# A change to a kernel

A Trainium2 kernel in Tile for eight cores. Each change is traced through the code before it is run; then its result is given, and at the end why.

## The inputs

From the reference program:

~~~python
kernel_name = 'mk_early_fusion_d1_tok_img1024_r4_fcc297'
~~~

The reference program's inputs, by name, type and shape, before any split over the cores:

~~~text
x: bfloat16 [32, 96, 96, 3]
txt: bfloat16 [32, 77, 256]
L0_tok_W: bfloat16 [256, 768]
L0_tok_b: bfloat16 [256]
L0_attn_Wq: bfloat16 [256, 256]
L0_attn_Wk: bfloat16 [256, 256]
L0_attn_Wv: bfloat16 [256, 256]
L0_attn_Wo: bfloat16 [256, 256]
L0_ffn_phi_w: bfloat16 [2048, 256]
L0_ffn_phi_b: bfloat16 [2048]
L0_ffn_expert_w: bfloat16 [64, 256, 256]
L0_ffn_expert_b: bfloat16 [64, 256]
~~~

## The kernel

This version passes the check below. Parts that the changes do not touch are left out, as marked.

~~~python
import numpy as np
import ml_dtypes
import concourse.bass as bass
import concourse.tile as tile
from concourse import mybir
from concourse.kernels.custom_comms.operand import get_peer_info
from concourse.libnrt import PhysicalAddress
from concourse.replica_groups import logical_to_physical_core_id
BF = mybir.dt.bfloat16
F32 = mybir.dt.float32
ACTF = mybir.ActivationFunctionType
ALU = mybir.AluOpType
AX = mybir.AxisListType
GROUPS = [list(range(8))]
CORES = ("core_a", "core_b", "hbm")
NB = 4
T = 113
NP = 36
C = 256
NH = 16
DH = 16
NE = 64
PS = 32
NS = NE * PS
SKEW = 0.0
ORDER = """
0N 13D 7N 4N 1N 6N 14P 9D 10P 5N 3N 12D 2N 17P 59D 19P 16A 33P 20D 11A 27P 31P 18A 28A 29P 21P 34D 32D 35P 30A
15A 23A 8N 24P 22A 44D 36A 39D 25D 132P 45A 26D 40A 46D 125A 47P 41D 42P 49D 48A 43D 54D 133D 50A 134G 74P 51D
60P 128A 75P 61P 55A 52P 68P 76A 56D 62A 53D 78D 77D 64D 82P 57P 63D 79D 58A 69P 83P 70A 116P 84A 65D 81D 80D
126A 72D 66D 88P 71D 96P 85D 86D 89P 110P 135G 67D 90A 87D 102P 73D 120P 103P 91D 97P 92D 111P 104A 112A 106D
117A 146P 147D 144P 37P 98A 118P 119A 145D 150P 93D 121A 151D 148P 142P 38A 149D 187P 114D 188D 127A 124A 122P
# ... lines 32 to 46 left out
FILL = 0.14
COLD = 0.22
def input_shard_spec():
    return {
        "x": (CORES, None, None, None),
        "txt": (CORES, None, None),
        "L0_ffn_expert_w": (CORES, None, None),
        "L0_ffn_expert_b": (CORES, None),
    }
def _constants():
    bf = ml_dtypes.bfloat16
    ident = np.eye(128, dtype=np.float32)
    rot = np.zeros((128, 128), np.float32)
    for i in range(64):
        rot[2 * i + 1, 2 * i] = -1.0
        rot[2 * i, 2 * i + 1] = 1.0
    sel = (np.arange(128)[:, None] % 32 == np.arange(128)[None, :] % 32).astype(np.float32)
    inv = 1.0 / 10000.0 ** (np.arange(0, DH, 2, dtype=np.float32) / DH)
    freqs = np.arange(T, dtype=np.float32)[:, None] * inv[None, :]
    cos = np.repeat(np.cos(freqs), 2, axis=1).T
    sin = np.repeat(np.sin(freqs), 2, axis=1).T
    cos = np.tile(cos, (8, 1))
    sin = np.tile(sin, (8, 1))
    mask = np.zeros((128, 2), np.float32)
    mask[:, 0] = (np.arange(128) // 16) % 2 == 0
    mask[:, 1] = (np.arange(128) // 16) % 2 == 1
    return np.concatenate([ident, rot, sel, cos, sin, mask], axis=1).astype(bf)
class Plan:
    def __init__(self, banks):
        self.ops = []
        self.banks = banks
    def op(self, name, eng, fn, deps=(), take=0, give=0, bias=0.0):
        self.ops.append(dict(name=name, eng=eng, fn=fn, deps=[d for d in deps if d], take=take, give=give))
        return name
    @staticmethod
    def lag(src, dst):
        if src == dst:
            return {"DVE": 0.13, "ACT": 0.13, "PE": 0.05}.get(src, 0.0)
        if dst == "DQ":
            return 0.6
        if src == "DQ":
            return 0.85
        if src == "NET" or dst == "NET":
            return 0.0
        if src == "PE" or dst == "PE":
            return 0.21
        return 0.15
# ... lines 94 to 123 left out
def route(arm, src, dst):
    base = arm.logical - arm.logical % 8
    phys = [logical_to_physical_core_id(base + r, arm.node_id_4) for r in (src, dst)]
    pa = [PhysicalAddress.from_phys(p, node_id=arm.node_id_4) for p in phys]
    return get_peer_info(pa[0], pa[1])
def kernel(tc, ins, outs):
# ... lines 130 to 137 left out
    with contextlib.ExitStack() as es:
        wp = es.enter_context(tc.sbuf_pool(name="wts", bufs=1))
        wk = es.enter_context(tc.sbuf_pool(name="wk", bufs=4))
        wb = es.enter_context(tc.sbuf_pool(name="wb", bufs=2))
        pb = es.enter_context(tc.psum_pool(name="pb", bufs=8))
        def gb():
            return pb.tile([128, 512], F32, name="ps", tag="b")
        def gp(shape, dt=F32):
            return pb.tile(shape, dt, name="ps", tag="b")
        nc.scalar.preload_act_table_set("natural_log_exp_and_others")
        def sb(name, shape, dt=BF):
            return wp.tile(shape, dt, name=name)
        mats = sb("mats", [128, 3 * 128 + 2 * T + 2])
        mask = sb("mask", [128, 2], F32)
# ... lines 152 to 156 left out
        phr = sb("phr", [128, 16, 256])
# ... lines 158 to 171 left out
        ident = mats[:, 0:128]
# ... lines 173 to 189 left out
        x2 = sb("x2", [T, NB, C + 1])
# ... lines 191 to 197 left out
        R = {}
        P = Plan(7)
        nop = lambda e: None
        def copier(e, o, i):
            if e == "DVE":
                nc.vector.tensor_copy(o, i)
            else:
                nc.scalar.copy(o, i)
# ... lines 206 to 209 left out
        def f_tw(half):
            def fn(e):
                ps = gp([96, 4, 256], BF)
                R["tw", half] = ps
                for q in range(4):
                    for o in range(2):
                        k0 = (half * 4 + q) * 96
                        nc.tensor.transpose(ps[:, q, o * 128:(o + 1) * 128], tw[:, o, k0:k0 + 96], ident)
            return fn
        def f_twe(half):
            return lambda e: copier(e, twT[:, half * 4:half * 4 + 4, :], R["tw", half][:])
        def f_xs(t):
            return lambda e: nc.vector.tensor_copy(xs2[:, t].rearrange("p n (l k) -> p l n k", l=2), xr[:, t].rearrange("p (l n k) -> p l n k", l=2, n=6))
        def f_xt(t):
            def fn(e):
                ps = gp([96, 6, 96], BF)
                R["xt", t] = ps
                for n2 in range(6):
                    nc.tensor.transpose(ps[:, n2, :], xs2[:, t, n2], ident[0:96, 0:96])
            return fn
        def f_xte(t, b):
            def fn(e):
                dst = xT[:, t, :, b * 64:b * 64 + 36].rearrange("p q (n m) -> p n m q", m=6)
                src = R["xt", t][:].rearrange("p m (b n q) -> p b n m q", b=2, n=6)[:, b]
                copier(e, dst, src)
            return fn
        def f_emb(t):
            def fn(e):
                ps = gp([128, 256])
                R["emb", t] = ps
                nc.tensor.matmul(ps[0:100, :], ones[0:1, 0:100], tb[:], start=True, stop=False)
                for q in range(8):
                    nc.tensor.matmul(ps[0:100, :], xT[:, t, q, 0:100], twT[:, q, :], start=False, stop=(q == 7))
            return fn
        def f_embe(t, b):
            return lambda e: copier(e, hbf[0:NP, 2 * t + b, :], R["emb", t][b * 64:b * 64 + 36, :])
# ... lines 246 to 258 left out
        def f_wr(wi, ih):
            def fn(e):
                ps = gp([128, 2, 256])
                R["wr", wi, ih] = ps
                for oh in range(2):
                    nc.tensor.matmul(ps[:, oh, :], wraw[:, wi, oh, ih * 128:(ih + 1) * 128], mats[:, 0:256], start=True, stop=True)
            return fn
        def f_wre(wi, ih):
            return lambda e: copier(e, wT[:, ih, 2 * wi:2 * wi + 2, :].rearrange("p r (o c) -> p o r c", o=2), R["wr", wi, ih][:].rearrange("p o (r c) -> p o r c", r=2))
        def f_wt(wi):
            def fn(e):
                ps = gp([128, 2, 256], BF)
                R["wt", wi] = ps
                for ih in range(2):
                    for oh in range(2):
                        nc.tensor.transpose(ps[:, ih, oh * 128:(oh + 1) * 128], wraw[:, wi, oh, ih * 128:(ih + 1) * 128], ident)
            return fn
        def f_wte(wi):
            return lambda e: copier(e, wT[:, :, 2 + wi, :], R["wt", wi][:])
        for wi in range(2):
# ... lines 279 to 281 left out
        for wi in range(2, 4):
# ... lines 283 to 286 left out
        def norm1(b):
            def s(e):
                R["st1", b] = wk.tile([T, 6], F32, name="st1")
                R["mv1", b] = wk.tile([T, 2], F32, name="mv1")
                nc.vector.bn_stats(R["st1", b][:], hbf[:, b, :])
                nc.vector.bn_aggr(R["mv1", b][:], R["st1", b][:])
            def l(e):
                R["rs1", b] = wk.tile([T, 1], F32, name="rs1")
                nc.scalar.activation(R["rs1", b][:], R["mv1", b][:, 1:2], ACTF.Ln, bias=epsc[0:T, :])
                nc.scalar.activation(R["rs1", b][:], R["rs1", b][:], ACTF.Exp, scale=-0.5)
            def n(e):
                nc.vector.tensor_scalar(xln[:, b, :], hbf[:, b, :], R["mv1", b][:, 0:1], R["rs1", b][:], ALU.subtract, ALU.mult)
            def tp(e):
                ps = gp([128, 2, T + 1], BF)
                R["lt", b] = ps
                for k in range(2):
                    nc.tensor.transpose(ps[:, k, 0:T], xln[:, b, k * 128:(k + 1) * 128], ident[0:T, 0:T])
# ... lines 304 to 310 left out
        qm = sb("qm", [128, 2, 2, NB, T])
# ... lines 312 to 314 left out
        P.op("mask", {"DVE": 0.1}, lambda e: nc.vector.tensor_copy(mask[:], mats[:, 384 + 2 * T:386 + 2 * T]), ["mats"])
        def qk(m, wi, h):
            w = slice(2 * h, 2 * h + 2)
            def mm(rr):
                def fn(e):
                    if rr == 0:
                        R["qk", m, wi, h] = gb()
                    pq = R["qk", m, wi, h]
                    for k in range(2):
                        nc.tensor.matmul(pq[:, rr * 256:rr * 256 + 226], wT[:, k, 2 * wi + rr, m * 128:(m + 1) * 128], xlT[:, k, w].rearrange("p b t -> p (b t)"), start=(k == 0), stop=(k == 1))
                return fn
            def half(rr):
                return R["qk", m, wi, h][:, rr * 256:rr * 256 + 226].rearrange("p (b t) -> p b t", b=2)
            def tcp(e):
                R["tc", m, wi, h] = wp.tile([128, 2, 2, T], BF, name="tc%d%d%d" % (m, wi, h))
                nc.scalar.copy(R["tc", m, wi, h][:].rearrange("p r b t -> p r (b t)"), R["qk", m, wi, h][:].rearrange("p (r c) -> p r c", r=2)[:, :, 0:226])
            def tm(rr):
                def fn(e):
                    tcx = R["tc", m, wi, h]
                    nc.vector.tensor_tensor(tcx[:, rr], tcx[:, rr], (sinb if rr else cosb), ALU.mult)
                return fn
            def add(e):
                tcx = R["tc", m, wi, h]
                if wi == 0:
                    R["tq", m, h] = wk.tile([128, 2, T], BF, name="tq")
                nc.vector.tensor_tensor(kT[:, m, w] if wi else R["tq", m, h][:], tcx[:, 0], tcx[:, 1], ALU.add)
            def msk(par):
                def fn(e):
                    if e == "ACT":
                        nc.scalar.mul(qm[:, m, par, w], R["tq", m, h][:], mask[:, par:par + 1])
                    else:
                        nc.vector.tensor_scalar(qm[:, m, par, w], R["tq", m, h][:], mask[:, par:par + 1], None, ALU.mult)
                return fn
            bias = SKEW * (NB - 2 * h)
            for rr in range(2):
                P.op(("qk", m, wi, rr, h), {"PE": 0.24}, mm(rr), [("wre", wi, 0), ("wre", wi, 1)] + [("lte", b) for b in (2 * h, 2 * h + 1)] + [("qk", m, wi, 0, h) if rr else None], take=1 - rr, bias=bias)
            P.op(("tc", m, wi, h), {"ACT": 0.43}, tcp, [("qk", m, wi, 1, h)], give=1, bias=bias)
            for rr in range(2):
                P.op(("tm", m, wi, rr, h), {"DVE": 0.19}, tm(rr), [("tc", m, wi, h)], bias=bias)
            P.op(("add", m, wi, h), {"DVE": 0.19}, add, [("tm", m, wi, 0, h), ("tm", m, wi, 1, h)], bias=bias)
            if wi == 0:
                for par in range(2):
                    P.op(("qm", m, par, h), {"DVE": 0.19}, msk(par), [("add", m, wi, h), "mask"], bias=bias)
        for h in range(2):
            for m in range(2):
                for wi in range(2):
                    qk(m, wi, h)
        def vmm(b):
            def fn(e):
                ps = gp([T, 256])
                R["v", b] = ps
                for k in range(2):
                    nc.tensor.matmul(ps[:], xlT[:, k, b, :], wT[:, k, 4, :], start=(k == 0), stop=(k == 1))
            return fn
        def vev(b):
            return lambda e: copier(e, va[:, b, :, 0:DH], R["v", b][:].rearrange("p (h d) -> p h d", h=NH))
        for b in range(NB):
            P.op(("v", b), {"PE": 0.25}, vmm(b), [("lte", b), ("wte", 2)], take=1)
            P.op(("ve", b), {"ACT": 0.27, "DVE": 0.34}, vev(b), [("v", b)], give=1)
        sq = sb("sq", [128, 20], F32)
        junk = sb("junk", [128, 1024])
        lsc = sb("lsc", [128, 1], F32)
        bad = sb("bad", [128, 1])
        flag = sb("flag", [1, 1], mybir.dt.int32)
        phf = phr[:].rearrange("p t d -> p (t d)")
        def f_sq(i):
            def fn(e):
                nc.scalar.activation(junk[:], phf[:, i * 1024:(i + 1) * 1024], ACTF.Square, scale=16.0 / 60.0, accum_out=sq[:, i:i + 1])
            return fn
        def f_sqb(e):
            nc.scalar.activation(sq[:, 4:20], R["pb"][:], ACTF.Square, scale=1.0 / 20.0)
        def f_bad(e):
            m = wk.tile([128, 1], F32, name="sqm")
            nc.vector.tensor_reduce(m[:], sq[:], AX.X, ALU.max)
            nc.vector.tensor_scalar(bad[:], m[:], 1.0, None, ALU.is_gt)
        def f_cnt(e):
            R["cnt"] = gp([128, 1])
            nc.tensor.matmul(R["cnt"][:], onesq[:], bad[:], start=True, stop=True)
        def f_lsc(e):
            nc.vector.tensor_scalar(lsc[:], R["cnt"][:], 0.5, None, ALU.is_lt)
            nc.vector.tensor_scalar(flag[:], R["cnt"][0:1, :], 0.5, None, ALU.is_gt)
        for i in range(4):
            P.op(("sq", i), {"ACT": 1.05}, f_sq(i), ["phr"])
        P.op("sqb", {"ACT": 0.2}, f_sqb, ["pb"], give=0.5)
        P.op("bad", {"DVE": 0.3}, f_bad, [("sq", i) for i in range(4)] + ["sqb"])
        P.op("cnt", {"PE": 0.1}, f_cnt, ["bad"], take=1)
        P.op("lsc", {"DVE": 0.2}, f_lsc, ["cnt"], give=1)
        ph2 = sb("ph2", [128, 16, 257])
        phT = sb("phT", [128, 2, NS])
        def f_pbe(e):
            nc.vector.tensor_copy(ph2[:, :, 256], R["pb"][:])
        def f_pb(e):
            R["pb"] = gp([128, 16], BF)
            nc.tensor.transpose(R["pb"][:], pbr[:], ident[0:16, 0:16])
        def f_ph(t):
            sl = slice(t * 8, t * 8 + 8)
            return lambda e: nc.gpsimd.tensor_tensor(ph2[:, sl, 0:256], phr[:, sl, :], phr[:, sl, 128:129].broadcast_to([128, 8, 256]), ALU.subtract)
        P.op("pb", {"PE": 0.1}, f_pb, ["phr"], take=1)
        P.op("pbe", {"DVE": 0.1}, f_pbe, ["pb"], give=0.5)
        for t in range(2):
            P.op(("ph", t), {"POOL": 3.6}, f_ph(t), ["phr"])
        def f_pt(k, g):
            def fn(e):
                ps = gp([128, 1024], BF)
                R["pt", k, g] = ps
                for t in range(8):
                    nc.tensor.transpose(ps[:, t * 128:(t + 1) * 128], ph2[:, g * 8 + t, k * 129:k * 129 + 128], ident)
            return fn
        def f_pte(k, g):
            return lambda e: copier(e, phT[:, k, g * 1024:(g + 1) * 1024], R["pt", k, g][:])
        for k in range(2):
            for g in range(2):
                P.op(("pt", k, g), {"PE": 0.54}, f_pt(k, g), [("ph", g), "pbe"], take=1)
                P.op(("pte", k, g), {"DVE": 0.6, "ACT": 0.9}, f_pte(k, g), [("pt", k, g)], give=1)
        h2 = sb("h2", [T, NB, C], F32)
        x2T = sb("x2T", [128, 2, NB, T])
        D = sb("D", [T, NB, 8, PS, 8])
        rsA = sb("rsA", [T, NB, NH], F32)
        CT = sb("CT", [128, NB, 16, T])
        xsE = phr[:].rearrange("p t d -> p (t d)").rearrange("p (j u d) -> p j u d", j=8, u=2)
        xgE = ph2[:].rearrange("p t d -> p (t d)")[:, 0:4096].rearrange("p (j f) -> p j f", j=8)
        xs = [sb("xs%d" % u, [128, 8, 256]) for u in range(2)]
        xg = [sb("xg%d" % u, [128, 8, 256]) for u in range(2)]
        XT = sb("XT", [128, 2, 2, 128])
        xc = sb("xc", [128, 2, 256], F32)
        mv3 = sb("mv3", [128, 2, 2], F32)
        rs3 = sb("rs3", [128, 2], F32)
        xt = sb("xt", [128, 2, 256])
        ys = sb("ys", [128, 2, 256])
        yg = sb("yg", [128, 2, 8, 256])
        ob = sb("ob", [T, NB, C])
        og = D[:].rearrange("p b j s n -> p (b j s n)").rearrange("p (b r c) -> p b r c", r=8, b=NB)
        last_am = []
        def batch(b):
            def A(r):
                def fn(e):
                    R["A", b, r] = gb()
                    for mp in range(4):
                        nc.tensor.matmul(
                            R["A", b, r][0:T, mp * T:(mp + 1) * T],
                            qm[r * 32:(r + 1) * 32, mp // 2, mp % 2, b, :], kT[r * 32:(r + 1) * 32, mp // 2, b, :], start=True, stop=True)
                return fn
            def Am(r):
                def fn(e):
                    nc.vector.tensor_reduce(
                        nmPs[b][:, :, r, 0], R["A", b, r][0:T, 0:452].rearrange("p (m t) -> p m t", m=4), AX.X, ALU.max, negate=True)
                return fn
            for r in range(4):
                P.op(("A", b, r), {"PE": 0.23}, A(r), [("add", m, 1, b // 2) for m in range(2)] + [("qm", m, par, b // 2) for m in range(2) for par in range(2)]
                     + [last_am[-2] if len(last_am) > 1 else None], take=1, bias=SKEW * (NB - b))
                P.op(("Am", b, r), {"DVE": 0.54}, Am(r), [("A", b, r)], give=1, bias=SKEW * (NB - b))
                last_am.append(("Am", b, r))
            def Bp(e):
                pm = gp([128, 4, T + 1], BF)
                R["B", b] = pm
                for mp in range(4):
                    nc.tensor.transpose(pm[:, mp, 0:T], nmPs[b][:, mp].rearrange("p r c -> p (r c)"), ident[0:T, 0:T])
            def Bc(e):
                R["nmT", b] = wk.tile([128, 4, T], BF, name="nmT")
                copier(e, R["nmT", b][:], R["B", b][:, :, 0:T])
            P.op(("Bp", b), {"PE": 0.24}, Bp, [("Am", b, r) for r in range(4)], take=1, bias=SKEW * (NB - b))
            P.op(("Bc", b), {"ACT": 0.43, "DVE": 0.3}, Bc, [("Bp", b)], give=1, bias=SKEW * (NB - b))
            def Cp(h):
                def fn(e):
                    nmT = R["nmT", b]
                    if h == 0:
                        R["pT", b] = wk.tile([T, NH, T], BF, name="pT")
                    rs = (2 * h, 2 * h + 1)
                    for r in rs:
                        R["C", b, r] = gb()
                    for r in rs:
                        nc.tensor.matmul(R["C", b, r][0:T, 0:452], onesm[r * 32:(r + 1) * 32, 0:T], nmT[r * 32:(r + 1) * 32].rearrange("p m t -> p (m t)"), start=True, stop=False)
                    for m in range(2):
                        for r in rs:
                            nc.tensor.matmul(
                                R["C", b, r][0:T, m * 226:m * 226 + 226].rearrange("p (a t) -> p a t", a=2),
                                kT[r * 32:(r + 1) * 32, m, b, :], qm[r * 32:(r + 1) * 32, m, :, b, :], start=False, stop=(m == 1))
                return fn
            def Cx(r):
                def fn(e):
                    nc.scalar.activation(R["pT", b][:, r * 4:r * 4 + 4, :].rearrange("p h t -> p (h t)"), R["C", b, r][0:T, 0:452], ACTF.Exp, scale=0.25)
                return fn
            for h in range(2):
                P.op(("C", b, h), {"PE": 0.42}, Cp(h), [("Bc", b)], take=2, bias=SKEW * (NB - b))
                for r in (2 * h, 2 * h + 1):
                    P.op(("Cx", b, r), {"ACT": 0.43}, Cx(r), [("C", b, h)], give=1, bias=SKEW * (NB - b))
            def Dp(e):
                po = gp([T, NH, DH + 1])
                R["D", b] = po
                for h in range(NH):
                    nc.tensor.matmul(po[:, h, :], R["pT", b][:, ((h % 8) // 2) * 4 + (h // 8) * 2 + h % 2, :], va[:, b, h, :], start=True, stop=True)
            def Dr(e):
                nc.vector.reciprocal(rsA[:, b, :], R["D", b][:, :, DH])
            def Do(e):
                R["on", b] = wk.tile([T, NH, DH], BF, name="on")
                nc.vector.tensor_tensor(R["on", b][:], R["D", b][:, :, 0:DH], rsA[:, b, :].unsqueeze(2).broadcast_to([T, NH, DH]), ALU.mult)
            P.op(("D", b), {"PE": 0.95}, Dp, [("Cx", b, r) for r in range(4)] + [("ve", b)], take=1, bias=SKEW * (NB - b))
            P.op(("Dr", b), {"DVE": 0.17}, Dr, [("D", b)], bias=SKEW * (NB - b))
            P.op(("Do", b), {"DVE": 0.34}, Do, [("Dr", b)], give=1, bias=SKEW * (NB - b))
            def Ep(e):
                ps = gp([128, 2, T + 1], BF)
                R["E", b] = ps
                onf = R["on", b][:].rearrange("p h d -> p (h d)")
                for k in range(2):
                    nc.tensor.transpose(ps[:, k, 0:T], onf[:, k * 128:(k + 1) * 128], ident[0:T, 0:T])
            def Ec(e):
                R["oT", b] = wk.tile([128, 2, T], BF, name="oT")
                copier(e, R["oT", b][:], R["E", b][:, :, 0:T])
            P.op(("Ep", b), {"PE": 0.13}, Ep, [("Do", b)], take=1, bias=SKEW * (NB - b))
            P.op(("Ec", b), {"ACT": 0.24, "DVE": 0.19}, Ec, [("Ep", b)], give=1, bias=SKEW * (NB - b))
            def Fp(e):
                ps = gp([T, 256])
                R["F", b] = ps
                for k in range(2):
                    nc.tensor.matmul(ps[:], R["oT", b][:, k, :], wT[:, k, 5, :], start=(k == 0), stop=(k == 1))
            def Fh(e):
                nc.vector.tensor_tensor(h2[:, b, :], R["F", b][:], hbf[:, b, :], ALU.add)
            def Fs(e):
                R["st", b] = wk.tile([T, 6], F32, name="st2")
                R["mv", b] = wk.tile([T, 2], F32, name="mv2")
                nc.vector.bn_stats(R["st", b][:], h2[:, b, :])
                nc.vector.bn_aggr(R["mv", b][:], R["st", b][:])
            def Fl(e):
                R["rs", b] = wk.tile([T, 1], F32, name="rs2")
                nc.scalar.activation(R["rs", b][:], R["mv", b][:, 1:2], ACTF.Ln, bias=epsc[0:T, :])
                nc.scalar.activation(R["rs", b][:], R["rs", b][:], ACTF.Exp, scale=-0.5)
            def Fx(e):
                nc.vector.tensor_scalar(x2[:, b, 0:C], h2[:, b, :], R["mv", b][:, 0:1], R["rs", b][:], ALU.subtract, ALU.mult)
            P.op(("Fp", b), {"PE": 0.27}, Fp, [("Ec", b), ("wte", 3)], take=1, bias=SKEW * (NB - b))
            P.op(("Fh", b), {"DVE": 0.34}, Fh, [("Fp", b)], give=1, bias=SKEW * (NB - b))
            P.op(("Fs", b), {"DVE": 0.54}, Fs, [("Fh", b)], bias=SKEW * (NB - b))
            P.op(("Fl", b), {"ACT": 0.42}, Fl, [("Fs", b)], bias=SKEW * (NB - b))
            P.op(("Fx", b), {"DVE": 0.32}, Fx, [("Fl", b)], bias=SKEW * (NB - b))
            def Gp(e):
                ps = gp([128, 2, T + 1], BF)
                R["G", b] = ps
                for k in range(2):
                    nc.tensor.transpose(ps[:, k, 0:T], x2[:, b, k * 129:k * 129 + 128], ident[0:T, 0:T])
            def Gc(e):
                if e == "DVE":
                    nc.vector.tensor_scalar(x2T[:, :, b, :], R["G", b][:, :, 0:T], lsc[:], None, ALU.mult)
                else:
                    nc.scalar.mul(x2T[:, :, b, :], R["G", b][:, :, 0:T], lsc[:])
            P.op(("Gp", b), {"PE": 0.13}, Gp, [("Fx", b)], take=1, bias=SKEW * (NB - b))
            P.op(("Gc", b), {"ACT": 0.33, "DVE": 0.19}, Gc, [("Gp", b), "lsc"], give=1, bias=SKEW * (NB - b))
            def H(u):
                def fn(e):
                    ps = gb()
                    R["H", b, u] = ps
                    for k in range(2):
                        nc.tensor.matmul(ps[0:T, :], x2T[:, k, b, :], phT[:, k, u * 512:(u + 1) * 512], start=(k == 0), stop=(k == 1))
                return fn
            def He(u):
                def fn(e):
                    if u == 0:
                        R["Ee", b] = wb.tile([T, 8, PS, 8], BF, name="E")
                    nc.scalar.activation(
                        R["Ee", b][:, u * 2:(u + 1) * 2].rearrange("p j s n -> p j n s"),
                        R["H", b, u][0:T].rearrange("p (j n s) -> p j n s", s=PS, j=2), ACTF.Exp)
                return fn
            for u in range(4):
                P.op(("H", b, u), {"PE": 0.53}, H(u), [("Gc", b), ("pte", 0, u // 2), ("pte", 1, u // 2)], take=1, bias=SKEW * (NB - b))
                P.op(("He", b, u), {"ACT": 0.48}, He(u), [("H", b, u), ("He", b, u - 1) if u else None, ("ID", b - 2) if b >= 2 else None], give=1, bias=SKEW * (NB - b))
            def It1(h):
                def fn(e):
                    if h == 0:
                        R["t1", b] = wb.tile([T, 8, 16, 8], BF, name="t1")
                    E = R["Ee", b]
                    eng = nc.gpsimd if e == "POOL" else nc.vector
                    eng.tensor_tensor(R["t1", b][:, h * 4:h * 4 + 4], E[:, h * 4:h * 4 + 4, 0:16], E[:, h * 4:h * 4 + 4, 16:32], ALU.add)
                return fn
            def It2(e):
                t1 = R["t1", b]
                t2 = wb.tile([T, 8, 8, 8], BF, name="t2")
                nc.vector.tensor_tensor(t2[:], t1[:, :, 0:8], t1[:, :, 8:16], ALU.add)
                t3 = wk.tile([T, 8, 4, 8], BF, name="t3")
                nc.vector.tensor_tensor(t3[:], t2[:, :, 0:4], t2[:, :, 4:8], ALU.add)
                R["t3", b] = t3
            def It4(e):
                t4 = wk.tile([T, 8, 8], F32, name="t4")
                nc.vector.tensor_reduce(t4[:], R["t3", b][:].rearrange("p j s n -> p j n s"), AX.X, ALU.add)
                R["rb", b] = wk.tile([T, 8, 8], BF, name="rb")
                with nc.allow_low_precision("bf16 softmax weights"):
                    nc.vector.reciprocal(R["rb", b][:].rearrange("p j n -> p (j n)"), t4[:].rearrange("p j n -> p (j n)"))
            def ID(e):
                nc.vector.tensor_tensor(D[:, b], R["Ee", b][:], R["rb", b][:].unsqueeze(2).broadcast_to([T, 8, PS, 8]), ALU.mult)
            on_dve = b == NB - 1
            for h in range(2):
                P.op(("It1", b, h), {"DVE": 0.34} if on_dve else {"POOL": 1.15, "DVE": 0.34}, It1(h), [("He", b, 2 * h + 1), ("It1", b, 0) if h else None], bias=SKEW * (NB - b))
            P.op(("It2", b), {"DVE": 0.66}, It2, [("It1", b, 0), ("It1", b, 1)], bias=SKEW * (NB - b))
            P.op(("It4", b), {"DVE": 0.94}, It4, [("It2", b)], bias=SKEW * (NB - b))
            P.op(("ID", b), {"DVE": 1.14}, ID, [("It4", b)], bias=SKEW * (NB - b))
        def slots(b):
            def J(g):
                def fn(e):
                    ps = gb()
                    R["J", b, g] = ps
                    for q in range(4):
                        t = g * 4 + q
                        for k in range(2):
                            nc.tensor.matmul(ps[:, q * T:(q + 1) * T], phT[:, k, t * 128:(t + 1) * 128], x2T[:, k, b, :], start=(k == 0), stop=(k == 1))
                return fn
            def Je(g):
                def fn(e):
                    nc.scalar.activation(CT[:, b, g * 4:g * 4 + 4, :].rearrange("p g t -> p (g t)"), R["J", b, g][:, 0:452], ACTF.Exp)
                return fn
            def Js(e):
                pc = gp([128, T])
                R["pc", b] = pc
                for t in range(16):
                    nc.tensor.matmul(pc[:], sel, CT[:, b, t, :], start=(t == 0), stop=(t == 15))
            def Jl(e):
                R["rcb", b] = wk.tile([128, T], BF, name="rcb")
                with nc.allow_low_precision("bf16 softmax weights"):
                    nc.vector.reciprocal(R["rcb", b][:], R["pc", b][:])
            def Jm(g):
                return lambda e: nc.vector.tensor_tensor(CT[:, b, g * 4:g * 4 + 4], CT[:, b, g * 4:g * 4 + 4], R["rcb", b][:].unsqueeze(1).broadcast_to([128, 4, T]), ALU.mult)
            for g in range(4):
                P.op(("J", b, g), {"PE": 0.47}, J(g), [("Gc", b), ("pte", 0, g // 2), ("pte", 1, g // 2)], take=1)
                P.op(("Je", b, g), {"ACT": 0.43}, Je(g), [("J", b, g)], give=1)
            P.op(("Js", b), {"PE": 0.93}, Js, [("Je", b, g) for g in range(4)], take=1)
            P.op(("Jl", b), {"DVE": 0.78}, Jl, [("Js", b)], give=1)
            for g in range(4):
                P.op(("Jm", b, g), {"DVE": 0.31}, Jm(g), [("Jl", b)])
        def xtilde(key, bs, u, j2, dst, cost):
            def mm(e):
                ps = gp([128, 2, 256])
                R[key, u, j2] = ps
                for jj in range(2):
                    j = j2 * 2 + jj
                    for b in bs:
                        nc.tensor.matmul(ps[:, jj, :], D[:, b, j, u * 16:(u + 1) * 16].rearrange("p s n -> p (s n)"), x2[:, b, 0:C], start=(b == bs[0]), stop=(b == bs[-1]))
            P.op((key, u, j2), {"PE": cost}, mm, [("ID", b) for b in bs], take=1)
            P.op((key + "e", u, j2), {"ACT": 0.48, "DVE": 0.6}, lambda e: copier(e, dst, R[key, u, j2][:]), [(key, u, j2)], give=1)
# ... lines 649 to 655 left out
        for u in range(2):
            for j2 in range(4):
                xtilde("XL", (3,), u, j2, xs[u][:, j2 * 2:j2 * 2 + 2, :], 0.27)
        def exchange(pieces, stream):
            with tc.collective(replica_groups=GROUPS, shared_outs=[o for o, i in pieces], sems=len(pieces), stream=stream) as cc:
                incs = [cc.remote_dma_broadcast_einops(o, i, remote_sem=sem, rearrange="R p S f -> S p R f") for (o, i), sem in zip(pieces, cc.sems)]
                for (o, i), sem, inc in zip(pieces, cc.sems, incs):
                    cc.wait_inc(sem, inc, acquire=[o])
        P.op("netE", {"NET": 0.0}, lambda e: exchange([(xgE, xsE.rearrange("p j u d -> p j (u d)"))], None), [("XEe", u, j) for u in range(2) for j in range(4)])
        P.op("netL", {"NET": 0.0}, lambda e: exchange([(xg[u][:], xs[u][:]) for u in range(2)], "late"), [("XLe", u, j) for u in range(2) for j in range(4)] + ["netE"])
# ... lines 666 to 668 left out
        def RE(e):
            R["px"] = gb()
            for r in range(8):
                nc.tensor.matmul(R["px"][:], ident, xgE[:, r, :], start=(r == 0), stop=False)
        def RL(u):
            def fn(e):
                for r in range(8):
                    nc.tensor.matmul(R["px"][:, u * 256:(u + 1) * 256], ident, xg[u][:, r, :], start=False, stop=(u == 1 and r == 7))
            return fn
# ... lines 678 to 680 left out
        def Oc(u):
            def fn(e):
                nc.vector.tensor_scalar(xc[:, u, :], R["px"][:, u * 256:(u + 1) * 256], -33000.0, 65000.0, ALU.max, ALU.min)
                st = wk.tile([128, 6], F32, name="st3")
                nc.vector.bn_stats(st[:], xc[:, u, :])
                nc.vector.bn_aggr(mv3[:, u, :], st[:])
            return fn
        def Ol(e):
            nc.gpsimd.tensor_tensor(rs3[:], mv3[:, :, 1], epsc[:].broadcast_to([128, 2]), ALU.add)
            nc.gpsimd.tensor_tensor(rs3[:], rs3[:], nhalf[:].broadcast_to([128, 2]), ALU.pow)
        def On(u):
            def fn(e):
                nc.vector.tensor_scalar(xc[:, u, :], xc[:, u, :], mv3[:, u, 0:1], rs3[:, u:u + 1], ALU.subtract, ALU.mult)
            return fn
        def Ot(e):
            nc.scalar.activation(xt[:].rearrange("p u d -> p (u d)"), xc[:].rearrange("p u d -> p (u d)"), ACTF.Tanh)
        def Op(e):
            ps = gp([128, 2, 2, 128], BF)
            R["O"] = ps
            for u in range(2):
                for k in range(2):
                    nc.tensor.transpose(ps[:, k, u, :], xt[:, u, k * 128:(k + 1) * 128], ident)
# ... lines 703 to 710 left out
        P.op("Ox", {"DVE": 0.34}, lambda e: nc.vector.tensor_copy(XT[:], R["O"][:]), ["Op"], give=1)
        def Pe(a):
            def fn(e):
                ps = gp([128, 256])
                R["P", a] = ps
                for k in range(3):
                    for nl in range(4):
                        n = a * 4 + nl
                        o = ps[nl * 32:(nl + 1) * 32, :]
                        if k < 2:
                            lhs = XT[:, k].rearrange("d u (p n) -> d (u p) n", n=8)[:, :, n]
                            nc.tensor.matmul(o, lhs, ewt[:, n, k, :], start=(k == 0), stop=False, tile_position=(0, nl * 32))
                        else:
                            nc.tensor.matmul(o, ones[0:1, 0:32], ebr[:, n, :], start=False, stop=True, tile_position=(0, nl * 32))
            return fn
        for a in range(2):
            P.op(("P", a), {"PE": 0.55}, Pe(a), ["Ox"], take=1)
            P.op(("ys", a), {"ACT": 0.27} if a == 0 else {"DVE": 0.34}, (lambda a: lambda e: copier(e, ys[:, a, :], R["P", a][:]))(a), [("P", a)], give=1)
        def gather(e):
            with tc.collective(replica_groups=GROUPS, shared_outs=[yg[:]], sems=2) as cc:
                incs = [cc.remote_dma_broadcast_einops(yg[:, a], ys[:, a], remote_sem=cc.sems[a], repeat="R p f -> S p R f") for a in range(2)]
                for a in range(2):
                    cc.wait_inc(cc.sems[a], incs[a], acquire=[yg[:, a]])
        P.op("agE", {"NET": 0.0}, gather, [("ys", 0), ("ys", 1)])
        P.op(("ag", 0), {"DQ": 1.47}, nop, [("ys", 0)])
        P.op(("ag", 1), {"DQ": 1.47}, nop, [("ys", 1)])
        def M(a, b):
            def fn(e):
                if a == 0:
                    R["M", b] = gp([T, 256])
                for j in range(8):
                    nc.tensor.matmul(R["M", b][:], CT[:, b, 2 * j + a, :], yg[:, a, j, :], start=(a == 0 and j == 0), stop=(a == 1 and j == 7))
            return fn
        for a in range(2):
            for b in range(NB):
                P.op(("M", a, b), {"PE": 1.05}, M(a, b), ["agE", ("ag", a)] + [("Jm", b, g) for g in range(4)] + [("M", 0, b) if a else None], take=1 - a, bias=NB - b)
                if a:
                    P.op(("Mo", b), {"DVE": 0.34}, (lambda b: lambda e: nc.vector.tensor_tensor(ob[:, b, :], R["M", b][:], h2[:, b, :], ALU.add))(b), [("M", 1, b)], give=1)
        with tc.manual_schedule(engines={mybir.EngineType.PE, mybir.EngineType.Activation, mybir.EngineType.DVE}):
            engine = {"P": "PE", "A": "ACT", "D": "DVE", "G": "POOL", "Q": "DQ", "N": "NET"}
            order = [(int(w[:-1]), engine[w[-1]]) for w in ORDER.split()]
            P.run(order, lambda: nc.tensor.matmul(warm[:], zt[:, 0:128], zt[:], start=True, stop=True))
        with tc.collective(replica_groups=GROUPS, shared_outs=[og], sems=NB) as cc:
            for arm in tc.SwitchCoreId([mybir.EngineType.Pool]):
                rank = arm.logical % 8
                peers = [route(arm, r, 0) for r in range(8)]
                if rank == 0:
                    cc.wait_entry_barrier(synchronizes=[og])
                for b in range(NB):
                    if rank == 0:
                        cc.wait_inc(cc.sems[b], sum(p.peer_dma_mask.bit_count() for p in peers[1:]), acquire=[og[:, b]])
                    else:
                        p = peers[rank]
                        cc.remote_dma(og[:, b, rank], ob[:, b], remote_sem=cc.sems[b], pid=p.peer_pid, routing_id=p.peer_routing_id, dma_engine_mask=p.peer_dma_mask)
        for b in range(NB):
            ov = out.rearrange("(r b) t c -> b t r c", b=NB)
            nc.scalar.dma_start(out[b], ob[:, b])
            nc.sync.dma_start(ov[b][:, 1:8], og[:, b, 1:8])
~~~

## The check

Each version is built for the chip and then run in the instruction-level simulator with its race detector on. The run must end, and the outputs must be finite and agree with the reference within bounds. A version can fail by a data race, a semaphore race, a deadlock, NaN or inf, wrong values, a read of memory that it has not written, or a refusal by the build. The simulator fills memory that was never written with NaN and refuses most reads of bytes that still belong to an earlier tile. Tile gives a tile its slot at its first write; tiles of one tag take their slots in the order in which the code first writes them, while other ready work may be reordered; a deadlock over slots is found when the kernel is built. The race detector takes semaphore waits and drains, with what follows from them, as order. Queue order serves between TensorE's matmuls and transposes, except in the row-tile case below; on another engine it does not order a compute instruction's write after an earlier compute instruction's read, whatever the distance. It also counts as data races, when nothing orders them, two engines on one PSUM bank and 32-partition quadrant, reads included; two matmuls from different row tiles of one tiling mode into one bank and quadrant; and two Pool instructions in which different Q7 cores both read or both write the same 16 partitions, the cores being counted from each operand's start partition. A wait on an engine's compute instruction covers its earlier compute instructions. Most reads of SBUF or PSUM bytes last written under another tensor's name are refused, padding included.

## Change 1, to the kernel above

~~~diff
--- before.py
+++ after.py
@@ -22,7 +22,6 @@
 NE = 64
 PS = 32
 NS = NE * PS
-SKEW = 0.0
 ORDER = """
 0N 13D 7N 4N 1N 6N 14P 9D 10P 5N 3N 12D 2N 17P 59D 19P 16A 33P 20D 11A 27P 31P 18A 28A 29P 21P 34D 32D 35P 30A
 15A 23A 8N 24P 22A 44D 36A 39D 25D 132P 45A 26D 40A 46D 125A 47P 41D 42P 49D 48A 43D 54D 133D 50A 134G 74P 51D
@@ -75,7 +74,7 @@
     def __init__(self, banks):
         self.ops = []
         self.banks = banks
-    def op(self, name, eng, fn, deps=(), take=0, give=0, bias=0.0):
+    def op(self, name, eng, fn, deps=(), take=0, give=0):
         self.ops.append(dict(name=name, eng=eng, fn=fn, deps=[d for d in deps if d], take=take, give=give))
         return name
     @staticmethod
@@ -345,16 +344,15 @@
                     else:
                         nc.vector.tensor_scalar(qm[:, m, par, w], R["tq", m, h][:], mask[:, par:par + 1], None, ALU.mult)
                 return fn
-            bias = SKEW * (NB - 2 * h)
             for rr in range(2):
-                P.op(("qk", m, wi, rr, h), {"PE": 0.24}, mm(rr), [("wre", wi, 0), ("wre", wi, 1)] + [("lte", b) for b in (2 * h, 2 * h + 1)] + [("qk", m, wi, 0, h) if rr else None], take=1 - rr, bias=bias)
-            P.op(("tc", m, wi, h), {"ACT": 0.43}, tcp, [("qk", m, wi, 1, h)], give=1, bias=bias)
+                P.op(("qk", m, wi, rr, h), {"PE": 0.24}, mm(rr), [("wre", wi, 0), ("wre", wi, 1)] + [("lte", b) for b in (2 * h, 2 * h + 1)] + [("qk", m, wi, 0, h) if rr else None], take=1 - rr)
+            P.op(("tc", m, wi, h), {"ACT": 0.43}, tcp, [("qk", m, wi, 1, h)], give=1)
             for rr in range(2):
-                P.op(("tm", m, wi, rr, h), {"DVE": 0.19}, tm(rr), [("tc", m, wi, h)], bias=bias)
-            P.op(("add", m, wi, h), {"DVE": 0.19}, add, [("tm", m, wi, 0, h), ("tm", m, wi, 1, h)], bias=bias)
+                P.op(("tm", m, wi, rr, h), {"DVE": 0.19}, tm(rr), [("tc", m, wi, h)])
+            P.op(("add", m, wi, h), {"DVE": 0.19}, add, [("tm", m, wi, 0, h), ("tm", m, wi, 1, h)])
             if wi == 0:
                 for par in range(2):
-                    P.op(("qm", m, par, h), {"DVE": 0.19}, msk(par), [("add", m, wi, h), "mask"], bias=bias)
+                    P.op(("qm", m, par, h), {"DVE": 0.19}, msk(par), [("add", m, wi, h), "mask"])
         for h in range(2):
             for m in range(2):
                 for wi in range(2):
@@ -444,6 +442,8 @@
         yg = sb("yg", [128, 2, 8, 256])
         ob = sb("ob", [T, NB, C])
         og = D[:].rearrange("p b j s n -> p (b j s n)").rearrange("p (b r c) -> p b r c", r=8, b=NB)
+        big = sb("big", [T, 2, NS], F32)
+        small = sb("small", [T, 2, NE], F32)
         last_am = []
         def batch(b):
             def A(r):
@@ -461,8 +461,8 @@
                 return fn
             for r in range(4):
                 P.op(("A", b, r), {"PE": 0.23}, A(r), [("add", m, 1, b // 2) for m in range(2)] + [("qm", m, par, b // 2) for m in range(2) for par in range(2)]
-                     + [last_am[-2] if len(last_am) > 1 else None], take=1, bias=SKEW * (NB - b))
-                P.op(("Am", b, r), {"DVE": 0.54}, Am(r), [("A", b, r)], give=1, bias=SKEW * (NB - b))
+                     + [last_am[-2] if len(last_am) > 1 else None], take=1)
+                P.op(("Am", b, r), {"DVE": 0.54}, Am(r), [("A", b, r)], give=1)
                 last_am.append(("Am", b, r))
             def Bp(e):
                 pm = gp([128, 4, T + 1], BF)
@@ -472,8 +472,8 @@
             def Bc(e):
                 R["nmT", b] = wk.tile([128, 4, T], BF, name="nmT")
                 copier(e, R["nmT", b][:], R["B", b][:, :, 0:T])
-            P.op(("Bp", b), {"PE": 0.24}, Bp, [("Am", b, r) for r in range(4)], take=1, bias=SKEW * (NB - b))
-            P.op(("Bc", b), {"ACT": 0.43, "DVE": 0.3}, Bc, [("Bp", b)], give=1, bias=SKEW * (NB - b))
+            P.op(("Bp", b), {"PE": 0.24}, Bp, [("Am", b, r) for r in range(4)], take=1)
+            P.op(("Bc", b), {"ACT": 0.43, "DVE": 0.3}, Bc, [("Bp", b)], give=1)
             def Cp(h):
                 def fn(e):
                     nmT = R["nmT", b]
@@ -495,9 +495,9 @@
                     nc.scalar.activation(R["pT", b][:, r * 4:r * 4 + 4, :].rearrange("p h t -> p (h t)"), R["C", b, r][0:T, 0:452], ACTF.Exp, scale=0.25)
                 return fn
             for h in range(2):
-                P.op(("C", b, h), {"PE": 0.42}, Cp(h), [("Bc", b)], take=2, bias=SKEW * (NB - b))
+                P.op(("C", b, h), {"PE": 0.42}, Cp(h), [("Bc", b)], take=2)
                 for r in (2 * h, 2 * h + 1):
-                    P.op(("Cx", b, r), {"ACT": 0.43}, Cx(r), [("C", b, h)], give=1, bias=SKEW * (NB - b))
+                    P.op(("Cx", b, r), {"ACT": 0.43}, Cx(r), [("C", b, h)], give=1)
             def Dp(e):
                 po = gp([T, NH, DH + 1])
                 R["D", b] = po
@@ -508,9 +508,9 @@
             def Do(e):
                 R["on", b] = wk.tile([T, NH, DH], BF, name="on")
                 nc.vector.tensor_tensor(R["on", b][:], R["D", b][:, :, 0:DH], rsA[:, b, :].unsqueeze(2).broadcast_to([T, NH, DH]), ALU.mult)
-            P.op(("D", b), {"PE": 0.95}, Dp, [("Cx", b, r) for r in range(4)] + [("ve", b)], take=1, bias=SKEW * (NB - b))
-            P.op(("Dr", b), {"DVE": 0.17}, Dr, [("D", b)], bias=SKEW * (NB - b))
-            P.op(("Do", b), {"DVE": 0.34}, Do, [("Dr", b)], give=1, bias=SKEW * (NB - b))
+            P.op(("D", b), {"PE": 0.95}, Dp, [("Cx", b, r) for r in range(4)] + [("ve", b)], take=1)
+            P.op(("Dr", b), {"DVE": 0.17}, Dr, [("D", b)])
+            P.op(("Do", b), {"DVE": 0.34}, Do, [("Dr", b)], give=1)
             def Ep(e):
                 ps = gp([128, 2, T + 1], BF)
                 R["E", b] = ps
@@ -520,8 +520,8 @@
             def Ec(e):
                 R["oT", b] = wk.tile([128, 2, T], BF, name="oT")
                 copier(e, R["oT", b][:], R["E", b][:, :, 0:T])
-            P.op(("Ep", b), {"PE": 0.13}, Ep, [("Do", b)], take=1, bias=SKEW * (NB - b))
-            P.op(("Ec", b), {"ACT": 0.24, "DVE": 0.19}, Ec, [("Ep", b)], give=1, bias=SKEW * (NB - b))
+            P.op(("Ep", b), {"PE": 0.13}, Ep, [("Do", b)], take=1)
+            P.op(("Ec", b), {"ACT": 0.24, "DVE": 0.19}, Ec, [("Ep", b)], give=1)
             def Fp(e):
                 ps = gp([T, 256])
                 R["F", b] = ps
@@ -540,11 +540,11 @@
                 nc.scalar.activation(R["rs", b][:], R["rs", b][:], ACTF.Exp, scale=-0.5)
             def Fx(e):
                 nc.vector.tensor_scalar(x2[:, b, 0:C], h2[:, b, :], R["mv", b][:, 0:1], R["rs", b][:], ALU.subtract, ALU.mult)
-            P.op(("Fp", b), {"PE": 0.27}, Fp, [("Ec", b), ("wte", 3)], take=1, bias=SKEW * (NB - b))
-            P.op(("Fh", b), {"DVE": 0.34}, Fh, [("Fp", b)], give=1, bias=SKEW * (NB - b))
-            P.op(("Fs", b), {"DVE": 0.54}, Fs, [("Fh", b)], bias=SKEW * (NB - b))
-            P.op(("Fl", b), {"ACT": 0.42}, Fl, [("Fs", b)], bias=SKEW * (NB - b))
-            P.op(("Fx", b), {"DVE": 0.32}, Fx, [("Fl", b)], bias=SKEW * (NB - b))
+            P.op(("Fp", b), {"PE": 0.27}, Fp, [("Ec", b), ("wte", 3)], take=1)
+            P.op(("Fh", b), {"DVE": 0.34}, Fh, [("Fp", b)], give=1)
+            P.op(("Fs", b), {"DVE": 0.54}, Fs, [("Fh", b)])
+            P.op(("Fl", b), {"ACT": 0.42}, Fl, [("Fs", b)])
+            P.op(("Fx", b), {"DVE": 0.32}, Fx, [("Fl", b)])
             def Gp(e):
                 ps = gp([128, 2, T + 1], BF)
                 R["G", b] = ps
@@ -555,8 +555,8 @@
                     nc.vector.tensor_scalar(x2T[:, :, b, :], R["G", b][:, :, 0:T], lsc[:], None, ALU.mult)
                 else:
                     nc.scalar.mul(x2T[:, :, b, :], R["G", b][:, :, 0:T], lsc[:])
-            P.op(("Gp", b), {"PE": 0.13}, Gp, [("Fx", b)], take=1, bias=SKEW * (NB - b))
-            P.op(("Gc", b), {"ACT": 0.33, "DVE": 0.19}, Gc, [("Gp", b), "lsc"], give=1, bias=SKEW * (NB - b))
+            P.op(("Gp", b), {"PE": 0.13}, Gp, [("Fx", b)], take=1)
+            P.op(("Gc", b), {"ACT": 0.33, "DVE": 0.19}, Gc, [("Gp", b), "lsc"], give=1)
             def H(u):
                 def fn(e):
                     ps = gb()
@@ -573,8 +573,8 @@
                         R["H", b, u][0:T].rearrange("p (j n s) -> p j n s", s=PS, j=2), ACTF.Exp)
                 return fn
             for u in range(4):
-                P.op(("H", b, u), {"PE": 0.53}, H(u), [("Gc", b), ("pte", 0, u // 2), ("pte", 1, u // 2)], take=1, bias=SKEW * (NB - b))
-                P.op(("He", b, u), {"ACT": 0.48}, He(u), [("H", b, u), ("He", b, u - 1) if u else None, ("ID", b - 2) if b >= 2 else None], give=1, bias=SKEW * (NB - b))
+                P.op(("H", b, u), {"PE": 0.53}, H(u), [("Gc", b), ("pte", 0, u // 2), ("pte", 1, u // 2)], take=1)
+                P.op(("He", b, u), {"ACT": 0.48}, He(u), [("H", b, u), ("He", b, u - 1) if u else None, ("ID", b - 2) if b >= 2 else None], give=1)
             def It1(h):
                 def fn(e):
                     if h == 0:
@@ -600,10 +600,10 @@
                 nc.vector.tensor_tensor(D[:, b], R["Ee", b][:], R["rb", b][:].unsqueeze(2).broadcast_to([T, 8, PS, 8]), ALU.mult)
             on_dve = b == NB - 1
             for h in range(2):
-                P.op(("It1", b, h), {"DVE": 0.34} if on_dve else {"POOL": 1.15, "DVE": 0.34}, It1(h), [("He", b, 2 * h + 1), ("It1", b, 0) if h else None], bias=SKEW * (NB - b))
-            P.op(("It2", b), {"DVE": 0.66}, It2, [("It1", b, 0), ("It1", b, 1)], bias=SKEW * (NB - b))
-            P.op(("It4", b), {"DVE": 0.94}, It4, [("It2", b)], bias=SKEW * (NB - b))
-            P.op(("ID", b), {"DVE": 1.14}, ID, [("It4", b)], bias=SKEW * (NB - b))
+                P.op(("It1", b, h), {"DVE": 0.34} if on_dve else {"POOL": 1.15, "DVE": 0.34}, It1(h), [("He", b, 2 * h + 1), ("It1", b, 0) if h else None])
+            P.op(("It2", b), {"DVE": 0.66}, It2, [("It1", b, 0), ("It1", b, 1)])
+            P.op(("It4", b), {"DVE": 0.94}, It4, [("It2", b)])
+            P.op(("ID", b), {"DVE": 1.14}, ID, [("It4", b)])
         def slots(b):
             def J(g):
                 def fn(e):
@@ -743,7 +743,7 @@
             return fn
         for a in range(2):
             for b in range(NB):
-                P.op(("M", a, b), {"PE": 1.05}, M(a, b), ["agE", ("ag", a)] + [("Jm", b, g) for g in range(4)] + [("M", 0, b) if a else None], take=1 - a, bias=NB - b)
+                P.op(("M", a, b), {"PE": 1.05}, M(a, b), ["agE", ("ag", a)] + [("Jm", b, g) for g in range(4)] + [("M", 0, b) if a else None], take=1 - a)
                 if a:
                     P.op(("Mo", b), {"DVE": 0.34}, (lambda b: lambda e: nc.vector.tensor_tensor(ob[:, b, :], R["M", b][:], h2[:, b, :], ALU.add))(b), [("M", 1, b)], give=1)
         with tc.manual_schedule(engines={mybir.EngineType.PE, mybir.EngineType.Activation, mybir.EngineType.DVE}):
@@ -762,7 +762,77 @@
                     else:
                         p = peers[rank]
                         cc.remote_dma(og[:, b, rank], ob[:, b], remote_sem=cc.sems[b], pid=p.peer_pid, routing_id=p.peer_routing_id, dma_engine_mask=p.peer_dma_mask)
-        for b in range(NB):
-            ov = out.rearrange("(r b) t c -> b t r c", b=NB)
-            nc.scalar.dma_start(out[b], ob[:, b])
-            nc.sync.dma_start(ov[b][:, 1:8], og[:, b, 1:8])
+        def store():
+            for b in range(NB):
+                ov = out.rearrange("(r b) t c -> b t r c", b=NB)
+                nc.scalar.dma_start(out[b], ob[:, b])
+                nc.sync.dma_start(ov[b][:, 1:8], og[:, b, 1:8])
+        store()
+        def exact(b):
+            for k in range(2):
+                ps = gp([128, T], BF)
+                nc.tensor.transpose(ps[:], x2[:, b, k * 129:k * 129 + 128], ident[0:T, 0:T])
+                nc.vector.tensor_copy(x2T[:, k, b, :], ps[:])
+            lg = big[:, 0]
+            ex = big[:, 1]
+            for u in range(4):
+                ps = gb()
+                for k in range(2):
+                    nc.tensor.matmul(ps[0:T, :], x2T[:, k, b, :], phT[:, k, u * 512:(u + 1) * 512], start=(k == 0), stop=(k == 1))
+                nc.vector.tensor_copy(lg[:, u * 512:(u + 1) * 512], ps[0:T, :])
+            bn = lg.rearrange("p (n s) -> p n s", s=PS)
+            en = ex.rearrange("p (n s) -> p n s", s=PS)
+            mx = small[:, 0, :]
+            sm = small[:, 1, :]
+            nc.vector.tensor_reduce(mx, bn, AX.X, ALU.max)
+            nc.vector.tensor_tensor(en, bn, mx.unsqueeze(2).broadcast_to([T, NE, PS]), ALU.subtract)
+            nc.scalar.activation(ex, ex, ACTF.Exp)
+            nc.vector.tensor_reduce(sm, en, AX.X, ALU.add)
+            nc.vector.reciprocal(sm, sm)
+            nc.vector.tensor_tensor(D[:, b].rearrange("p j s n -> p j n s"), ex.rearrange("p (j n s) -> p j n s", j=8, s=PS), sm.rearrange("p (j n) -> p j n", j=8).unsqueeze(3).broadcast_to([T, 8, 8, PS]), ALU.mult)
+            bs = lg.rearrange("p (n s) -> p s n", s=PS)
+            es_ = ex.rearrange("p (n s) -> p s n", s=PS)
+            nc.vector.tensor_reduce(mx[:, 0:PS], bs, AX.X, ALU.max)
+            nc.vector.tensor_tensor(en, bn, mx[:, 0:PS].unsqueeze(1).broadcast_to([T, NE, PS]), ALU.subtract)
+            nc.scalar.activation(ex, ex, ACTF.Exp)
+            nc.vector.tensor_reduce(sm[:, 0:PS], es_, AX.X, ALU.add)
+            nc.vector.reciprocal(sm[:, 0:PS], sm[:, 0:PS])
+            cb = wb.tile([T, 8, PS, 8], BF, name="E")[:].rearrange("p j s n -> p (j s n)")
+            nc.vector.tensor_tensor(cb.rearrange("p (n s) -> p n s", s=PS), en, sm[:, 0:PS].unsqueeze(1).broadcast_to([T, NE, PS]), ALU.mult)
+            for t in range(16):
+                ps = gp([128, T], BF)
+                nc.tensor.transpose(ps[:], cb[:, t * 128:(t + 1) * 128], ident[0:T, 0:T])
+                nc.vector.tensor_copy(CT[:, b, t, :], ps[:])
+        unsafe = nc.values_load(flag[:], min_val=0, max_val=1)
+        with tc.If(unsafe > 0):
+            for b in range(NB):
+                exact(b)
+            for u in range(2):
+                for j in range(8):
+                    ps = gp([128, 256])
+                    for b in range(NB):
+                        nc.tensor.matmul(ps[:], D[:, b, j, u * 16:(u + 1) * 16].rearrange("p s n -> p (s n)"), x2[:, b, 0:C], start=(b == 0), stop=(b == NB - 1))
+                    nc.vector.tensor_copy(xs[u][:, j, :], ps[:])
+            exchange([(xg[u][:], xs[u][:]) for u in range(2)], None)
+            R["px"] = gb()
+            for u in range(2):
+                for r in range(8):
+                    nc.tensor.matmul(R["px"][:, u * 256:(u + 1) * 256], ident, xg[u][:, r, :], start=(u == 0 and r == 0), stop=(u == 1 and r == 7))
+            for f in (Oc(0), Oc(1), Ol, On(0), On(1)):
+                f("DVE")
+            nc.scalar.activation(xt[:].rearrange("p u d -> p (u d)"), xc[:].rearrange("p u d -> p (u d)"), ACTF.Tanh)
+            Op("PE")
+            nc.vector.tensor_copy(XT[:], R["O"][:])
+            for a in range(2):
+                Pe(a)("PE")
+                nc.vector.tensor_copy(ys[:, a, :], R["P", a][:])
+            gather("NET")
+            for b in range(NB):
+                for a in range(2):
+                    M(a, b)("PE")
+                nc.vector.tensor_tensor(ob[:, b, :], R["M", b][:], h2[:, b, :], ALU.add)
+            with tc.collective(replica_groups=GROUPS, shared_outs=[og], sems=NB) as cc:
+                incs = [cc.remote_dma_broadcast_einops(og[:, b], ob[:, b], remote_sem=cc.sems[b], repeat="R p f -> S p R f") for b in range(NB)]
+                for b in range(NB):
+                    cc.wait_inc(cc.sems[b], incs[b], acquire=[og[:, b]])
+            store()
~~~

### Trace

**Step 1. The hunks, in order.**
- `SKEW`, the `bias` parameter of `op` and every printed `bias=` argument go. `op` never stored `bias`.
- `big` [113, 2, 2048] F32 (16384 B per partition) and `small` [113, 2, 64] F32 (512 B) join pool `wts`.
- The final stores become `store()`, called once at the same place.
- `exact(b)` uses PSUM tag "b" and `wb` tag "E", and touches x2T, big, small, D, CT.
- `values_load(flag)` and a `tc.If` hold `exact`, a rebuild of xs, an exchange, the expert part, `gather`, M, a broadcast of ob into og, and a second `store()`.

**Step 2. Does dropping `bias` alter the schedule?** `self.ops.append(dict(name=name, eng=eng, fn=fn, deps=..., take=take, give=give))` omits it, so `run` cannot read it from an op. `SKEW` was 0.0. Dependencies, `take` and `give` are unchanged, and so is the numbering that ORDER uses. A keyword in an omitted `P.op` line would be refused, but those lines cannot be seen.

**Step 3. Space.** The added growth is 16896 B. Large printed tiles: phr 8192, ph2 8224, phT 8192, four xs/xg 16384, yg 8192, D 16384, CT 14464, eight tc 7232, qm 3616, h2 4096, x2 2056, x2T 1808, junk 2048, ob 2048, XT/xc/xt/ys 5120, mats 1224: about 109 KB. `wk` with four buffers (pT 3616, nmT 904, on 512, t3 512, tq and oT 452 each, others small) is about 28.6 KB. `wb` is 2 × 7168 = 14336. With the new tiles this comes to about 169 KB. The Trainium skill's SBUF page gives about 208 KiB usable. Weights, wT, twT, expert weights and normalisation tiles are allocated in omitted lines, and their uses suggest some 50 KB, so a complete total cannot be formed and the margin may be thin or negative. This stays an open build risk, not a finding.

**Step 4. Is `flag` written before it is loaded?** `nc.vector.tensor_scalar(flag[:], R["cnt"][0:1, :], 0.5, None, ALU.is_gt)` writes the [1, 1] int32 tile in op "lsc". It yields 0 or 1, matching `min_val=0, max_val=1`. The load is traced later and Tile orders it after that write. Every value of cnt comes from `onesq` times `bad`, and `bad` from all 20 columns of sq: four by `f_sq`, sixteen by `f_sqb`.

**Step 5. Can cores disagree on the branch and hang in its collectives?** The flag depends on phr and pbr. The sharding dictionary names x, txt and the expert weight and bias, not the phi inputs, so each core checks the same phi and scale. All eight take the same side. For ordinary drawn inputs the test compares scaled squares with 1.0; values in the usual range leave the flag 0, though the omitted inputs cannot be calculated here.

**Step 6. `exact`, PSUM.** For b = 0, k = 0, `gp([128, T], BF)` takes one bank-padded slot of tag "b"; the transpose outputs BF, its input dtype. One VectorE copy evacuates it. The four logit groups use a [128, 512] F32 bank each, two matmuls with start at k = 0, and one copy. For the last t = 15, a transpose and one copy again. Each tile has its last reader before the next wraparound needs its slot, so eight slots turn over. Tiles held from the main part have their last reads in the listed ops. No circular slot wait appears.

**Step 7. `exact`, bytes.** `lg` is written in four pieces 0:512 through 1536:2048 before the first reduce. `mx` is [113, 64] and is filled before the subtract; `en` writes all of `ex` before Exp; `sm` is filled before its reciprocal. The second softmax writes `mx[:, 0:32]` before broadcasting and `sm[:, 0:32]` before use. Every `big` or `small` byte read has a writer under that name. Only 113 partitions of `big` and `small` are addressed throughout.

The VectorE operands are SBUF, or a single PSUM input for copies. Access patterns have at most three free dimensions: D is j, n, s = 8, 8, 32. `reciprocal` and the sum reductions output F32, so the low-precision check has no bf16 sum to refuse. The new E tile reuses a `wb` slot, with the same 4096 B shape; its older users end at `ID`, and it is completely written before its transpose.

**Step 8. The layouts.** phT columns are read as n·32+s in `exact`, matching `He`. D is written in j, n, s order into j, s, n storage. CT tile t gets columns t·128 onward with partition (n s), as in `J`. Both softmax axes agree with the main path. Leaving out `lsc` is consistent, since that multiplier is 0 on the unsafe branch.

**Step 9. The rebuild and collectives.** For u = 0, j = 0, four matmuls accumulate over b and one copy fills `xs[0][:, 0, :]`; the last fills `xs[1][:, 7, :]`. `exchange` waits with `acquire` on both xg tiles. The px bank is started once, at u = 0, r = 0, which clears the bank's bits; columns 256:512 are first met at u = 1 with start false. Does that add to stale data? The skill's PSUM page says a write without `first_mm` overwrites where the bit is clear, so it is correct. `Oc` through `Pe` then run in data order, with R entries replaced by each function. `M(0, b)` allocates, `M(1, b)` closes.

**Step 10. D, og and two stores.** og is a view of D. The first `store()` reads og by DMA, and the branch writes D afterwards. The same tile carries the dependence, and Tile tracks the DMA read before the VectorE write. Remote arrivals into og in the new collective are declared through `shared_outs=[og]` and acquired one b at a time before the second store. Output bytes are stored twice, through the same DRAM tensor with Tile tracking write after write. The first exit on rank 0 waits for its peers' data as before.

**Step 11. Weighing.** No race, unwritten read or wrong index was found. The riskiest new access is the branch's write of D over bytes still read as og. It is closed by both being the same tile `D`, with `store()` traced first. What remains is the build: about 16.5 KiB of added space, and collectives inside `tc.If`. The printed lines show neither refused, though the space doubt is real. The forecast is a pass, with a build refusal as the main alternative.

Verdict before the run: it passes the check (chance of passing: 62 in 100).

### Result

The version was refused by the build.

~~~text
ValueError: Not enough space for pool "wb" with 14 kb per partition, max_allocated=0 in MemoryType.SB. There was 1.59375 kb per partition left
Pool allocated at kernel.py:162
~~~

## Trying a fix

Step 3 of the trace left this open as a space doubt. The message's 14 kb is pool "wb", two buffers of 7168 B; 1.59375 kb is what remained. `big` and `small` took 16.5 kb, so 12.40625 kb is missing. A repair must house both halves of `big` in the dead bytes of `phr` and `ph2`.

~~~diff
--- before.py
+++ after.py
@@ -154,5 +154,5 @@
         hbf = sb("hbf", [T, NB, C])
         tb = sb("tb", [1, C])
-        phr = sb("phr", [128, 16, 256])
+        phr = wp.tile([128, 16, 256], BF, name="phr", tag="phr")
         pbr = sb("pbr", [16, 128])
         ewt = sb("ewt", [128, 8, 2, 256])
@@ -398,5 +398,5 @@
         P.op("cnt", {"PE": 0.1}, f_cnt, ["bad"], take=1)
         P.op("lsc", {"DVE": 0.2}, f_lsc, ["cnt"], give=1)
-        ph2 = sb("ph2", [128, 16, 257])
+        ph2 = wp.tile([128, 16, 257], BF, name="ph2", tag="ph2")
         phT = sb("phT", [128, 2, NS])
         def f_pbe(e):
@@ -443,5 +443,4 @@
         ob = sb("ob", [T, NB, C])
         og = D[:].rearrange("p b j s n -> p (b j s n)").rearrange("p (b r c) -> p b r c", r=8, b=NB)
-        big = sb("big", [T, 2, NS], F32)
         small = sb("small", [T, 2, NE], F32)
         last_am = []
@@ -774,6 +773,6 @@
                 nc.tensor.transpose(ps[:], x2[:, b, k * 129:k * 129 + 128], ident[0:T, 0:T])
                 nc.vector.tensor_copy(x2T[:, k, b, :], ps[:])
-            lg = big[:, 0]
-            ex = big[:, 1]
+            lg = big[0][:]
+            ex = big[1][:]
             for u in range(4):
                 ps = gb()
@@ -806,4 +805,5 @@
         unsafe = nc.values_load(flag[:], min_val=0, max_val=1)
         with tc.If(unsafe > 0):
+            big = [wp.tile([T, NS], F32, name="big%d" % i, tag=t) for i, t in enumerate(("phr", "ph2"))]
             for b in range(NB):
                 exact(b)
~~~

Each half needs 8192 B; the slots hold 8192 and 8224 B. Only `small` then adds space, so 17.59375 kb should remain for the 14 kb pool. `exact` and the rebuild read neither `phr` nor `ph2`, and both halves are written before they are read. The new risk is a slot handed over inside `tc.If` from tiles used by the early exchange; a second fault in the branch's collectives may also have been hidden by the refusal. Chance of passing: 72 in 100.

The patched version passed the check.

The run confirms that the patched version builds and passes; it was not run on a chip. It shows neither how much space was left nor that the branch's arithmetic is right, since nothing printed shows the flag set. The patch cures the fault: both halves of `big` take existing slots. These two slots were not the only possible home, as the try's "must" says: `yg`, for one, also holds 8192 B, and the branch does not use it until `gather` rewrites it. It gives up their freedom, since in the branch their first writes must wait for the last uses of `phr` and `ph2`.

## Why change 1 failed

The deciding rule is that the slots of all SBUF pools open at the same time must fit together in a partition; it follows from the message, and the Trainium skill's SBUF page gives about 208 KiB usable. In a pool with one buffer per tag, tiles of one tag share one slot, sized to the largest, so scratch under an existing tag adds only what exceeds that size.

Before the change no such scratch existed, and pool `wb` fitted with 1.59375 + 16.5 − 14 = 4.09375 KiB over. The late branch needs neither `phr` nor `ph2`: `phT` already holds the transposed values, and the early exchange and `RE` come earlier in the code.

On a chip. The build refuses this version, so no program exists and nothing reaches a chip.

The trace in hindsight. Step 3 reached the right place and let it go: "This stays an open build risk, not a finding." Its own figures were about 169 KB printed and "some 50 KB" for the omitted tiles, together some 219 KB. The limit it cited, about 208 KiB, is about 212,800 B, so the sum already overshot by about 6 KB; "may be thin or negative" was never subtracted out. KB and KiB were also mixed.

The printed uses put a rough size on the tiles that the step could not see. `ewt`, whose declaration the patch's diff prints, needs 8192 B. If the others are bf16, `wT` likely needs 6144 B, and `twT`, `ebr` and `wraw` about 4096 B each. The step's 50 KB is near but somewhat low: the message's shortfall is 12.40625 KiB, or 12,704 B, against the 6 KB that its figures give.

Step 11 then gave a pass against that arithmetic. The `wb` count of 14336 B was correct. The runs showed no second fault.

To carry over. When a change adds a large tile to a kernel whose SBUF is nearly full, add up all SBUF pools open at the same time in bytes, sizing undeclared tiles from their printed uses, and subtract from the limit. Scratch for a late, rare branch should be checked against tiles whose contents are no longer needed there.
